# A change to a kernel

A Trainium2 kernel in raw Bass. Each change is traced through the code before it is run; then its result is given, and at the end why.

## The inputs

From the reference program:

~~~python
kernel_name = 'mk_early_fusion_d1_tok_img1024_r4_8d2848'
~~~

The reference program's inputs, by name, type and shape:

~~~text
x: float32 [16, 3, 96, 96]
txt: float32 [16, 128, 256]
L0_tok_W: float32 [768, 256]
L0_tok_b: float32 [256]
L0_tok_cls_token: float32 [1, 1, 256]
L0_attn_W_qkv: float32 [768, 256]
L0_attn_W_o: float32 [256, 256]
L0_ffn_router_w: float32 [256, 8]
L0_ffn_w1: float32 [8, 256, 1024]
L0_ffn_b1: float32 [8, 1024]
L0_ffn_w2: float32 [8, 1024, 256]
L0_ffn_b2: float32 [8, 256]
L0_ffn_gamma: float32 [8, 256]
L0_ffn_beta: float32 [8, 256]
~~~

## The kernel

This version passes the check below. Parts that the changes do not touch are left out, as marked.

~~~python
from collections import namedtuple
from contextlib import ExitStack
import numpy as np
import concourse.bass as bass
from concourse import mybir
F32 = mybir.dt.float32
F16 = mybir.dt.float16
BF16 = mybir.dt.bfloat16
I32 = mybir.dt.int32
U32 = mybir.dt.uint32
ALU = mybir.AluOpType
ACT = mybir.ActivationFunctionType
AX = mybir.AxisListType
P = 128
NB, CH, IMG, PATCH = 16, 3, 96, 16
GRID = IMG // PATCH
NPATCH = GRID * GRID
KP = CH * PATCH * PATCH // P
D = 256
KD = D // P
TXT = 128
S = 1 + NPATCH + TXT
SR = S + 1
TAIL = S - P
HEAD = 1 + NPATCH
NH, DK = 16, 16
PAIRS = NH // 2
E, FF = 8, 1024
KF = FF // P
N = NB * S
TR = 2 * P
REG = N + TR
XROW = D + 2
UNITS = (2 * N + E * (P - 1)) // P
NS = E + 1
NP = (UNITS - E) // 2
TILES = NP + NS
WSCALE = 64.0
VSCALE = 8.0
NEG = -1.0e30
LN1_EPS = 1e-5
MOE_EPS = 1e-6
MSCALE = 16.0
# ... lines 44 to 49 stand in the diff
    if isinstance(value, int):
        eng.wait_ge(sem, value)
        return
    value = eng.to_reg(value)
    eng.wait_ge(stood, 1)
    eng.wait_ge(sem, value)
class Chain:
    def __init__(self, eng, sem, base, stood=None):
        self.eng, self.sem, self.base, self.stood, self.n = eng, sem, base, stood, 0
    def __call__(self, ins, alone=False):
        self.n += 1
        ins.then_inc(self.sem, 1)
        if alone:
            wait_apart(self.eng, self.sem, self.base + self.n, self.stood)
        else:
            self.eng.wait_ge(self.sem, self.base + self.n)
Setup = namedtuple("Setup", "ident pad b1s tc ctot cum took tf ntf gap zf zg ge gp ni table ends")
def setup_views(stage):
    at = [0]
    def take(parts, n, dtype=F32):
        v = stage[0:parts, at[0]:at[0] + n]
        at[0] += n
        return v if dtype == F32 else v.bitcast(dtype)
    te = lambda v: v.rearrange("o (t e) -> o t e", e=E)
    return Setup(ident=take(P, P), b1s=take(P, E * KF), table=take(1, 2 * TILES, I32), pad=take(P, 2 * XROW), tc=take(1, TILES * E + E + TILES), ctot=take(1, E),
                 cum=take(1, 16 * E).rearrange("o (g i e) -> o g i e", g=2, i=4), took=take(1, 6 * E).rearrange("o (i e) -> o i e", i=3),
                 tf=take(1, 3 * TILES).rearrange("o (i t) -> o i t", i=3), ntf=te(take(1, 2 * E)), gap=te(take(1, 2 * E)),
                 zf=take(1, E), zg=take(1, E), ge=te(take(1, TILES * E)), gp=te(take(1, TILES * E)), ni=te(take(1, 3 * E, I32)),
                 ends=take(1, E, I32))
def two_halves(rows):
    return rows.rearrange("(h p) c -> p h c", p=P)
# ... lines 81 to 87 stand in the diff
    row = sp.value_load(table[0:1, bass.ds(t + TILES, 1)], min_val=0, max_val=E * REG)
    sp.dma_start(x_buffers(a)[:, c, 0:nh], two_halves(a["slots"][bass.ds(row, nh * P), :])).then_inc(a["x_in"][c], 16)
def stage_attention(nc, a, wts):
    W1H, W1L, W2H, W2L = wts
    with ExitStack() as ctx:
        sb = lambda n, s, d: ctx.enter_context(nc.sbuf_tensor(n, s, d))
        ps = lambda n, s, d=F32: ctx.enter_context(nc.psum_tensor(n, s, d))
        sem = lambda n: ctx.enter_context(nc.semaphore(n))
        ident = sb("ident", [P, P], F32)
        ident_b = sb("ident_b", [P, P], BF16)
        minus_h = sb("minus_h", [P, P], F16)
        mask_m = sb("mask_m", [P, P], BF16)
        mask_t = sb("mask_t", [P, TAIL], BF16)
        cosT = sb("cosT", [P, S], F32)
        sinT = sb("sinT", [P, S], F32)
        upper = sb("upper", [P, P], BF16)
        ones_b = sb("ones_b", [P, 2], BF16)
        route_c = sb("route_c", [P, 24], F32)
        wq_h = sb("wq_h", [P, KD, 3 * D], F16)
        wq_l = sb("wq_l", [P, KD, 3 * D], F16)
        wo_h = sb("wo_h", [P, KD, D], F16)
        wo_l = sb("wo_l", [P, KD, D], F16)
        rw = sb("rw", [P, KD, E], F32)
        mhalf = sb("mhalf", [P, 2, 1], F32)
        minus = sb("minus", [P, 2, 1], F32)
        H = sb("H", [P, 2, D], F32)
        st1 = sb("st1", [P, 2, 6], F32)
        mv1 = sb("mv1", [P, 2, 2], F32)
        rs1 = sb("rs1", [P, 2, 1], F32)
        nm1 = sb("nm1", [P, 2, 1], F32)
        nb1 = sb("nb1", [P, 2, 1], F32)
        xn = sb("xn", [P, 2, D], F32)
        xh = sb("xh", [P, 2, KD, 2 * P], F16)
        xl = sb("xl", [P, 2, KD, 2 * P], F16)
        rc = sb("rc", [P, 2, 2, S], F32)
        qkhl = sb("qkhl", [P, 8 * S], F16)
        qkh, qkl = [qkhl[:, h * 4 * S:(h + 1) * 4 * S].rearrange("p (a q t) -> p a q t", a=2, q=2) for h in range(2)]
        rsn = qkhl[:, :].bitcast(F32).rearrange("p (a q t) -> p a q t", a=2, q=2)
        VZ = sb("VZ", [P, 2, 2, NH, 2 * DK], F32)
        onesZ = sb("onesZ", [P, 2, 2 * DK], F32)
        QA = sb("QA", [P, 2, PAIRS, SR], F16)
        KA = a["rows"][:, 0:3 * PAIRS * SR // 2].bitcast(F16).rearrange("p (a j t) -> p a j t", a=3, j=PAIRS)
        mx_m = sb("mx_m", [P, 2, PAIRS], F32)
        mx_t = sb("mx_t", [P, 8], F32)
        mT_m = sb("mT_m", [2 * PAIRS, 2, P], F16)
        mT_t = sb("mT_t", [8, 2, P], F16)
        PT = sb("PT", [P, 2, PAIRS, S], F32)
        PTt = sb("PTt", [P, 2, PAIRS, TAIL], F32)
        oT = sb("oT", [P, KD, S], F32)
        ohl = sb("ohl", [P, 2, KD, 2 * P], F16)
        oh, ol = ohl[:, 0], ohl[:, 1]
        x2T = sb("x2T", [P, KD, 2 * P], F32)
        HR = sb("HR", [P, 2, D], F32)
        st2 = sb("st2", [P, 2, 6], F32)
        mv2 = sb("mv2", [P, 2, 2], F32)
        rs2 = sb("rs2", [P, 2, 1], F32)
        nm2 = sb("nm2", [P, 2, 1], F32)
        nb2 = sb("nb2", [P, 2, 1], F32)
        XR = sb("XR", [P, 2, 2, XROW], F32)
        m8 = sb("m8", [P, 2, 8], F32)
        i8 = sb("i8", [P, 2, 8], U32)
        idf = sb("idf", [P, 2, 2], F32)
        df = sb("df", [P, 2, 1], F32)
        ed = sb("ed", [P, 2, 1], F32)
        e1 = sb("e1", [P, 2, 1], F32)
        spare = a["rows"][:, 3 * PAIRS * SR // 2:]
        onehot, prod = [spare[:, i * 4 * E:(i + 1) * 4 * E].rearrange("p (a c e) -> p a c e", a=2, c=2) for i in range(2)]
        cnt = sb("cnt", [P, 2, E], BF16)
        run = sb("run", [P, E], BF16)
        bases = sb("bases", [P, E], BF16)
        slotf = sb("slotf", [P, 2, 2], F32)
        slotu = sb("slotu", [P, 2, 2], U32)
        twin = QA[:, :, :, :].rearrange("p a j t -> p (a j t)").bitcast(F32)
        XR2 = twin[:, 0:4 * XROW].rearrange("p (a c w) -> p a c w", a=2, c=2)
        slotu2 = twin[:, 4 * XROW:4 * XROW + 4].bitcast(U32).rearrange("p (a c) -> p a c", a=2)
        stg = a["stage"][:, :].rearrange("p (a f) -> p a f", a=2)
        v = setup_views(a["stage"])
        cum, took, tf, ntf, gap = v.cum, v.took, v.tf, v.ntf, v.gap
        ctot, zf, zg, ge, gp, ni, tc_, table, ends = v.ctot, v.zf, v.zg, v.ge, v.gp, v.ni, v.tc, v.table, v.ends
        pads = v.pad.rearrange("p (h c) -> p h c", h=2)
# ... lines 168 to 181 left out
        AS = [ps("AS0", [P, 512]), ps("AS1", [P, 512])]
        AT = [ps("AT0", [P, 512]), ps("AT1", [P, 512])]
        LG, RK = (A6[:, w:w + 2 * E].rearrange("p (a e) -> p a e", a=2) for w in (2 * E, 0))
        acc = [bank[:, 0:D] for bank in (A7, AS[0], AS[1], AT[0], AT[1])]
        EARLY = P // NPATCH
        names = ("tokw_in tokb_in emb_mm emb_ok pe_out const_in qwo_in h_in hr_in w1st w2st cleared ready wcv w1hi w2hi w1lo w2lo "
# ... lines 188 to 190 left out
                 "lg_ps df_ok ed_ok cnt_ok rk_ps slot_ok row_ok scattered norm_step route_step place_step norm_step2 scattered2 c_in cleared_tab setup_step ends_ok tab pads").split()
# ... lines 192 to 194 left out
        def await_(eng, name, value):
            if isinstance(value, int) and value <= 0:
                return
            eng.wait_ge(s[name], value)
        def there(b):
            return not isinstance(b, int) or 0 <= b < NB
# ... lines 201 to 203 left out
        def await_scattered(eng, b):
            if b != ASIDE:
                await_(eng, "scattered", 64 * min(b, ASIDE))
        def rows_of(b):
            return H if b == NB - 1 else HR
        def rounds(eng, one):
            for b in range(NB + 4):
                one(b, b % 2)
        CONSTS = [(ident, "ident"), (ident_b, "ident_b"), (minus_h, "minus_h"), (mask_m, "mask_m"), (mask_t, "mask_t"),
                  (cosT, "cosT"), (sinT, "sinT"), (upper, "upper"), (bases, "bases"), (ones_b, "ones_b"), (route_c, "route_c")]
        @block.sync
        def _(sp):
# ... lines 216 to 222 left out
            def load_text(dst, b, landed):
                sp.dma_start(dst[0:1, 0, :], a["cls"].rearrange("a b d -> (a b) d")).then_inc(landed, 16)
                sp.dma_start(dst[HEAD:P, 0, :], txt[bass.ds(b * TXT, P - HEAD), :]).then_inc(landed, 16)
                sp.dma_start(dst[0:TAIL, 1, :], txt[bass.ds(b * TXT + P - HEAD, TAIL), :]).then_inc(landed, 16)
            def load_patches(dst, b, landed):
                if dst is H and b < EARLY:
                    src = emb[b * NPATCH:(b + 1) * NPATCH, 0, :]
                else:
                    src = a["pe_rows"][bass.ds(b * NPATCH, NPATCH), :]
# ... lines 232 to 265 left out
            def store_h2(b):
                sp.wait_ge(s["h2_ok"], b + 1)
                rows = rows_of(b)
                sp.dma_start(a["out"][bass.ds(b * S, P), :], rows[:, 0, :]).then_inc(s["h2_out"], 16)
                sp.dma_start(a["out"][bass.ds(b * S + P, TAIL), :], rows[0:TAIL, 1, :]).then_inc(s["h2_out"], 16)
# ... lines 271 to 275 left out
            def store_first_pad():
                sp.wait_ge(s["c_in"], 16 * 4)
                sp.dma_start(two_halves(a["slots"][E * REG:E * REG + TR, :]), pads).then_inc(s["pads"], 16)
# ... lines 279 to 314 left out
            store_pads(nc, sp, range(E // 2), a, pads, ends, s["pads"])
            sp.wait_ge(s["h2_out"], 32 * NB)
            sp.wait_ge(s["pads"], 16 * (E + 1))
# ... lines 318 to 324 left out
        def _(pool):
# ... lines 326 to 367 left out
            def gates(b):
# ... lines 369 to 375 left out
                nc.gpsimd.tensor_scalar(e1[:, :, :], ed[:, :, :], 1.0, None, ALU.add).then_inc(s["gate_step"], 1)
# ... lines 377 to 379 left out
                nc.gpsimd.tensor_tensor(to[:, :, 0, D:D + 1], e1[:, :, :], minus[:, :, :], ALU.pow).then_inc(s["gate_step"], 1)
                pool.wait_ge(s["gate_step"], 2 * b + 2)
                nc.gpsimd.tensor_tensor(to[:, :, 1, D:D + 1], to[:, :, 0, D:D + 1], ed[:, :, :], ALU.mult).then_inc(s["row_ok"], 1)
            def scatter(b, half):
# ... lines 384 to 390 left out
                for c in range(2):
                    nc.gpsimd.indirect_dma_start(
                        out=a["slots"], out_offset=bass.IndirectOffsetOnAxis(ap=slot[0:n, half, c:c + 1], axis=0),
# ... lines 394 to 396 left out
            first = route_c[:, 18:22].rearrange("p (a b) -> p a b", a=2)
# ... lines 398 to 429 left out
        def _(act):
# ... lines 431 to 436 left out
            nc.scalar.activation(wo_h[:, :, :], wo32, ACT.Copy, scale=WSCALE).then_inc(s["wcv"], 1)
# ... lines 438 to 476 left out
                        nc.scalar.activation(PT[:, odd, a0:a0 + n, :],
                                             AT[odd][:, 0:n * S].rearrange("p (j t) -> p j t", j=n),
                                             ACT.Exp, scale=DK ** -0.5).then_inc(s["exp_ok"], 1)
                    else:
                        nc.scalar.activation(PTt[0:TAIL, odd, :, :],
                                             AT[odd][0:TAIL, 0:PAIRS * TAIL].rearrange("p (j t) -> p j t", j=PAIRS),
                                             ACT.Exp, scale=DK ** -0.5).then_inc(s["exp_ok"], 1)
            def load_w1(b):
                await_(act, "w1lo", b)
                act.dma_start(stg[:, 0, :].rearrange("p (a f) -> p a f", a=1),
                             a["w1"].rearrange("e (k p) f -> p (e k) f", p=P)[:, bass.ds(b, 1), :]).then_inc(s["w1st"], 16)
            def load_w2(b):
                await_(act, "w2lo", b)
                act.dma_start(stg[:, 1, :].rearrange("p (a f) -> p a f", a=4),
                             a["w2"].rearrange("e (k p) f -> p (e k) f", p=P)[:, bass.ds(b * 4, 4), :]).then_inc(s["w2st"], 16)
            def w_high(b, which):
                n, high, landed, done = ((1, W1H, "w1st", "w1hi"), (4, W2H, "w2st", "w2hi"))[which]
                act.wait_ge(s[landed], 16 * b + 16)
                nc.scalar.activation(high[:, bass.ds(b * n, n), :], stg[:, which, :].rearrange("p (a f) -> p a f", a=n),
                                     ACT.Copy, scale=WSCALE).then_inc(s[done], 1)
            def o_high(b):
                act.wait_ge(s["on_ok"], b + 1)
                await_(act, "pj_ps", b)
                nc.scalar.activation(oh[:, :, 0:S], oT[:, :, :], ACT.Copy).then_inc(s["oh_ok"], 1)
            def x2_turned(b):
                act.wait_ge(s["x2t_ps"], b + 1)
                nc.scalar.activation(x2T[:, :, :], A7[:, :].rearrange("p (k t) -> p k t", k=KD), ACT.Copy).then_inc(s["x2t_ok"], 1)
            def x2_copy(b):
                act.wait_ge(s["x2_ok"], b + 1)
                await_scattered(act, b)
                if b == ASIDE:
                    act.wait_ge(s["st_ps"], 8 * NB)
                twice = xn[:, :, :].rearrange("p a (c d) -> p a c d", c=1).to_broadcast([P, 2, 2, D])
                nc.scalar.activation(buffers_of(b)[0][:, :, :, 0:D], twice, ACT.Copy).then_inc(s["x2b_ok"], 1)
            def gate_exp(b):
                act.wait_ge(s["df_ok"], b + 1)
                nc.scalar.activation(ed[:, :, :], df[:, :, :], ACT.Exp).then_inc(s["ed_ok"], 1)
            def one(b, par):
                if there(b - 4):
                    x2_apply(b - 4)
                if there(b - 3):
                    o_high(b - 3)
                if there(b - 2):
                    exps(b - 2, 0)
                if there(b) and there(b - 1):
                    load_w1(b)
                    load_w2(b)
                if there(b - 1):
                    v_copy(b - 1, 1 - par)
                if there(b - 4):
                    x2_turned(b - 4)
                if there(b):
                    highs(b)
                if there(b - 2):
                    exps(b - 2, 1)
                    exps(b - 2, 2)
                if there(b - 4):
                    gate_exp(b - 4)
                    if b == NB + 1:
                        exps(b - 2, 3)
                    x2_copy(b - 4)
                if there(b + 1) and there(b):
                    xn_apply(b + 1)
                if there(b - 2) and b != NB + 1:
                    exps(b - 2, 3)
                if there(b):
                    w_high(b, 0)
                if there(b + 1) and there(b):
                    x_high(b + 1, 1 - par)
                if there(b):
                    w_high(b, 1)
                if there(b + 1) and there(b):
                    x_low(b + 1, 1 - par)
            xn_apply(0)
            x_high(0, 0)
            x_low(0, 0)
            load_w1(0)
            load_w2(0)
            act.wait_ge(s["wcv"], 4)
            rounds(act, one)
# ... lines 557 to 562 stand in the diff
                for t in tiles:
                    n = tok_tiles[t][1]
                    dve.wait_ge(s["emb_mm"], t + 1)
                    nc.vector.tensor_tensor(emb[0:n, t, :], acc[t][0:n, :], pb[0:n, :], ALU.add).then_inc(s["emb_ok"], 1)
            def low_weights():
                dve.wait_ge(s["wcv"], 2)
                nc.vector.scalar_tensor_tensor(out=wq_l[:, :, :], in0=wq32, scalar=WSCALE, in1=wq_h[:, :, :],
                                               op0=ALU.mult, op1=ALU.subtract).then_inc(s["wcv"], 1)
                nc.vector.scalar_tensor_tensor(out=wo_l[:, :, :], in0=wo32, scalar=WSCALE, in1=wo_h[:, :, :],
                                               op0=ALU.mult, op1=ALU.subtract).then_inc(s["wcv"], 1)
            dve.wait_ge(s["tokb_in"], 16)
            dve.wait_ge(s["cleared"], 1)
            embed(range(1))
            def stats(link, src, st, mv, nm, ve):
                for half in range(2):
                    ins = nc.vector.bn_stats(st[:, half, :], src[:, half, :])
                link(ins, alone=True)
                for half in range(2):
                    ins = nc.vector.bn_aggr(mv[:, half, :], st[:, half, :])
                link(ins)
                nc.vector.tensor_scalar(nm[:, :, :], mv[:, :, 0:1], -1.0, None, ALU.mult)
                return nc.vector.tensor_scalar(ve[:, :, :], mv[:, :, 1:2], LN1_EPS, None, ALU.add)
            def norm1_stats(b):
                link = Chain(dve, s["norm_step"], 2 * b, s["cleared"])
                dve.wait_ge(s["h_in"], 64 * b + 64)
                await_(dve, "xn_ok", b)
                stats(link, H, st1, mv1, nm1, rs1).then_inc(s["ve1_ok"], 1)
            def rotate(b):
                dve.wait_ge(s["qk_ps"], b + 1)
                await_(dve, "lo_ok", b)
                for dst, table in ((rc, cosT), (rsn, sinT)):
                    if dst is rsn:
                        await_(dve, "qk_in", 192 * b)
                    nc.vector.tensor_tensor(dst[:, :, :, :], AQ[:, :, 0:2 * S].rearrange("p a (q t) -> p a q t", q=2),
                                            table[:, :].rearrange("p (o q t) -> p o q t", o=1, q=1).to_broadcast([P, 2, 2, S]),
                                            ALU.mult).then_inc(s["rt_ok"], 1)
            def maxima(b, r):
                for odd in range(2):
                    dve.wait_ge(s["s_ps"], 8 * b + 2 * r + odd + 1)
                    if r < 2:
                        nc.vector.tensor_reduce(mx_m[:, odd, 4 * r:4 * r + 4],
                                                AS[odd][:, :].rearrange("p (j t) -> p j t", j=4), AX.X, ALU.max).then_inc(s["s_max"], 1)
                    else:
                        a0, n, gap = TAIL_UNITS[r - 2]
                        nc.vector.tensor_reduce(mx_t[:, odd * 4 + a0:odd * 4 + a0 + n],
                                                AS[odd][:, 0:n * S].rearrange("p (j t) -> p j t", j=n), AX.X, ALU.max).then_inc(s["s_max"], 1)
            def maxima_turned(b, par):
                dve.wait_ge(s["mt_ps"], b + 1)
                nc.vector.scalar_tensor_tensor(out=mT_m[:, par, :], in0=AS[0][0:2 * PAIRS, 0:P], scalar=-1.0 / MSCALE,
                                               in1=mT_m[:, par, :], op0=ALU.mult, op1=ALU.add).then_inc(s["mt_ok"], 1)
                nc.vector.scalar_tensor_tensor(out=mT_t[:, par, :], in0=AS[0][0:8, P:2 * P], scalar=-1.0 / MSCALE,
                                               in1=mT_t[:, par, :], op0=ALU.mult, op1=ALU.add).then_inc(s["mt_ok"], 1)
            def w_low(b, which):
                n, high, low, made, done = ((1, W1H, W1L, "w1hi", "w1lo"), (4, W2H, W2L, "w2hi", "w2lo"))[which]
                dve.wait_ge(s[made], b + 1)
                nc.vector.scalar_tensor_tensor(out=low[:, bass.ds(b * n, n), :], in0=stg[:, which, :].rearrange("p (a f) -> p a f", a=n),
                                               scalar=WSCALE, in1=high[:, bass.ds(b * n, n), :],
                                               op0=ALU.mult, op1=ALU.subtract).then_inc(s[done], 1)
            RS, NS2 = 4, 2
            both = [bank[:, 0:KD * S].rearrange("p (k t) -> p k t", k=KD) for bank in AT]
            def o_sums(b):
                dve.wait_ge(s["sum_ps"], b + 1)
                await_(dve, "oh_ok", b)
                await_(dve, "ol_ok", b)
                nc.vector.reciprocal(oT[:, :, :], both[1]).then_inc(s["rc_ok"], 1)
            def o_norm(b):
                dve.wait_ge(s["pv_ps"], b + 1)
                dve.wait_ge(s["rc_ok"], b + 1)
                nc.vector.tensor_tensor(oT[:, :, :], both[0], oT[:, :, :], ALU.mult).then_inc(s["on_ok"], 1)
            def o_low(b):
                dve.wait_ge(s["oh_ok"], b + 1)
                nc.vector.tensor_tensor(ol[:, :, 0:S], oT[:, :, :], oh[:, :, 0:S], ALU.subtract).then_inc(s["ol_ok"], 1)
            def residual(b, link):
                dve.wait_ge(s["pj_ps"], b + 1)
                rows = rows_of(b)
                if rows is HR:
                    dve.wait_ge(s["hr_in"], 64 * b + 64)
                else:
                    dve.wait_ge(s["xn_ok"], b + 1)
                nc.vector.scalar_tensor_tensor(out=rows[:, :, :], in0=A7[:, :].rearrange("p (a t) -> p a t", a=2),
# ... lines 643 to 645 left out
            def choose(b, link):
# ... lines 647 to 653 left out
                nc.vector.tensor_tensor(df[:, :, :], m8[:, :, 1:2], m8[:, :, 0:1], ALU.subtract).then_inc(s["df_ok"], 1)
                link(nc.vector.tensor_tensor(idf[:, :, :], i8[:, :, 0:2],
                                             route_c[:, 16:18].rearrange("p (a o) -> p a o", o=1).to_broadcast([P, 2, 2]), ALU.add))
                link(nc.vector.tensor_tensor(onehot[:, :, :, :], route_c[:, 0:E].rearrange("p (a c e) -> p a c e", a=1, c=1).to_broadcast([P, 2, 2, E]),
# ... lines 658 to 740 left out
            nc.vector.tensor_scalar(gap[:, 0, :], took[:, 1, 0:E], -float(TR), float(REG), ALU.mult, ALU.add)
            link(nc.vector.tensor_scalar(gap[:, 1, :], took[:, 2, 0:E], -float(P), float(REG), ALU.mult, ALU.add))
            link(nc.vector.tensor_tensor(zg, took[:, 1, 1:E + 1], took[:, 1, 0:E], ALU.subtract))
            link(nc.vector.scalar_tensor_tensor(out=gap[:, 1, :], in0=zg, scalar=float(TR), in1=gap[:, 1, :],
# ... lines 745 to 758 left out
            link(nc.vector.scalar_tensor_tensor(out=tf[:, 1, NP:TILES], in0=took[:, 1, 0:1].to_broadcast([1, NS]), scalar=float(TR),
# ... lines 760 to 768 left out
        def _(pe):
            mm = nc.tensor.matmul
            def embed(tiles):
                for t in tiles:
                    r0, n = tok_tiles[t]
                    for k in range(KP):
                        if t == 0:
                            pe.wait_ge(patch_in[k], 16)
                        ins = mm(acc[t][0:n, :], pt[:, k, r0:r0 + n], pw[:, k, :], start=(k == 0), stop=(k == KP - 1))
# ... lines 778 to 782 left out
            def three(out, xh_, xl_, wh_, wl_, start, stop):
                mm(out, xh_, wh_, start=start, stop=False)
                mm(out, xh_, wl_, start=False, stop=False)
                return mm(out, xl_, wh_, start=False, stop=stop)
            def turn(dst, src, done):
                for k in range(KD):
                    for half in range(2):
                        ins = mm(dst[:, k * 2 * P + half * P:k * 2 * P + half * P + P], src[:, half, k * P:(k + 1) * P], ident[:, :],
                                 start=(k == 0 and half == 0), stop=True, is_transpose=True, skip_group_check=True)
                ins.then_inc(s[done], 1)
# ... lines 793 to 797 left out
            def x_lessen(b, par):
                pe.wait_ge(s["xh_ok"], b + 1)
                for k in range(KD):
                    ins = mm(A6[:, k * 2 * P:(k + 1) * 2 * P], minus_h[:, :], xh[:, par, k, :], start=False, stop=True,
                             skip_group_check=True)
                ins.then_inc(s["xs_ps"], 1)
            def project_qk(b, par):
                pe.wait_ge(s["xl_ok"], b + 1)
                await_(pe, "rt_ok", 2 * b)
                for c in range(4):
                    w = slice(c * P, c * P + P)
                    out = AQ[:, c // 2, (c % 2) * S:(c % 2 + 1) * S]
                    for k in range(KD):
                        mm(out, wq_h[:, k, w], xh[:, par, k, 0:S], start=(k == 0), stop=False)
                        mm(out, wq_h[:, k, w], xl[:, par, k, 0:S], start=False, stop=False)
                        ins = mm(out, wq_l[:, k, w], xh[:, par, k, 0:S], start=False, stop=(k == KD - 1))
# ... lines 814 to 824 left out
            def scores(b, par, r):
# ... lines 826 to 828 left out
                for odd in range(2):
                    wait_bank(b, 2 * r + odd + 1)
                    if r < 2:
                        mm(AS[odd][:, :].rearrange("p (j t) -> p j t", j=4), ident_b[:, :],
                           mask_m[:, :].rearrange("p (j t) -> p j t", j=1).to_broadcast([P, 4, P]), start=True, stop=False,
                           skip_group_check=True)
                    else:
                        n = TAIL_UNITS[r - 2][1]
                        mm(AS[odd][:, 0:n * S].rearrange("p (j t) -> p j t", j=n)[:, :, P:S], ident_b[:, :],
                           mask_t[:, :].rearrange("p (j t) -> p j t", j=1).to_broadcast([P, n, TAIL]),
                           start=True, stop=False, skip_group_check=True)
                if r < 2:
                    for j in range(4):
                        for odd in range(2):
                            rows = slice(64 * odd, 64 * odd + 64)
                            ins = mm(AS[odd][:, j * P:(j + 1) * P], QA[rows, par, 4 * r + j, 0:P], KA[rows, b % 3, 4 * r + j, 0:P],
                                     start=False, stop=(j == 3), skip_group_check=True)
                            if j == 3:
                                ins.then_inc(s["s_ps"], 1)
                else:
                    a0, n, gap = TAIL_UNITS[r - 2]
                    for g in range(2):
                        for j in range(n):
                            jj = a0 + g * gap + j
                            for odd in range(2):
                                rows = slice(64 * odd, 64 * odd + 64)
                                ins = mm(AS[odd][64 * g:64 * g + TAIL, j * S:(j + 1) * S], QA[rows, par, jj, P:S],
                                         KA[rows, b % 3, jj, 0:S], start=False, stop=True, skip_group_check=True)
                                if g == 1 and j == n - 1:
                                    ins.then_inc(s["s_ps"], 1)
            def maxima_turn(b):
                pe.wait_ge(s["s_max"], 8 * b + 8)
                nc.tensor.transpose(AS[0][0:2 * PAIRS, 0:P], mx_m[:, :, :].rearrange("p a j -> p (a j)"), ident[:, :])
                nc.tensor.transpose(AS[0][0:8, P:2 * P], mx_t[:, :], ident[:, :]).then_inc(s["mt_ps"], 1)
            def scores_turned(b, par, r):
# ... lines 864 to 869 left out
                for j in range(n):
                    for odd in range(2):
                        rows = slice(64 * odd, 64 * odd + 64)
                        if r < 3:
                            ins = mm(AT[odd][:, j * S:(j + 1) * S], KA[rows, b % 3, a0 + j, 0:P], QA[rows, par, a0 + j, 0:S],
                                     start=True, stop=True, skip_group_check=True)
                        else:
                            ins = mm(AT[odd][0:TAIL, j * TAIL:(j + 1) * TAIL], KA[rows, b % 3, j, P:S], QA[rows, par, j, P:S],
                                     start=True, stop=True, skip_group_check=True)
                        if j == n - 1:
                            ins.then_inc(s["st_ps"], 1)
            def weighted(b, what, weights):
                for c in range(2):
                    wait_apart(pe, s["sel_ok"], 7 * b + (4, 6)[c], s["cleared"])
                    for odd in range(2):
                        for j in range(4 * c, 4 * c + 4):
                            rows = slice(32 * (j % 4), 32 * (j % 4) + 32)
                            mm(AT[what][rows, c * S:(c + 1) * S], weights(0, j, odd), PT[:, odd, j, :],
                               start=(c == 0 and odd == 0), stop=False, skip_group_check=True)
                wait_apart(pe, s["sel_ok"], 7 * b + 7, s["cleared"])
                for c in range(2):
                    for odd in range(2):
                        for j in range(4 * c, 4 * c + 4):
                            rows = slice(32 * (j % 4), 32 * (j % 4) + 32)
                            ins = mm(AT[what][rows, c * S + P:(c + 1) * S], weights(1, j, odd), PTt[:, odd, j, :],
                                     start=False, stop=(c == 1 and odd == 1), skip_group_check=True)
# ... lines 896 to 902 left out
            def project(b):
                pe.wait_ge(s["ol_ok"], b + 1)
                await_(pe, "x2t_ok", b)
                for half in range(2):
                    for k in range(KD):
                        t = slice(half * P, half * P + P)
                        ins = three(A7[:, half * D:(half + 1) * D], oh[:, k, t], ol[:, k, t], wo_h[:, k, :], wo_l[:, k, :],
                                    k == 0, k == KD - 1)
                ins.then_inc(s["pj_ps"], 1)
            def x2_turn(b):
                pe.wait_ge(s["x2_ok"], b + 1)
                turn(A7, xn, "x2t_ps")
            def logits(b):
                pe.wait_ge(s["x2t_ok"], b + 1)
                pe.wait_ge(s["v_ok"], 2 * min(b + 4, NB))
                await_(pe, "slot_ok", b)
                for half in range(2):
                    for k in range(KD):
                        ins = mm(LG[:, half, :], x2T[:, k, half * P:(half + 1) * P], rw[:, k, :],
                                 start=(k == 0), stop=(k == KD - 1))
                ins.then_inc(s["lg_ps"], 1)
            def ranks(b):
                pe.wait_ge(s["cnt_ok"], b + 1)
                await_(pe, "slot_ok", b)
                if b == NB - 1:
                    for i, part in enumerate((run[:, :], cnt[:, 0, :], cnt[:, 1, :])):
                        mm(AQ[:, 0, 0:E], ones_b[:, 0:1].to_broadcast([P, P]), part, start=(i == 0), stop=(i == 2))
                for half in range(2):
                    out = RK[:, half, :]
                    mm(out, upper[:, :], cnt[:, half, :], start=True, stop=False)
                    ones = ones_b[:, 0:1].to_broadcast([P, P])
                    mm(out, ones, bases[:, :], start=False, stop=False)
                    if half:
                        mm(out, ones, cnt[:, 0, :], start=False, stop=False)
                    ins = mm(out, ones, run[:, :], start=False, stop=True)
                ins.then_inc(s["rk_ps"], 1)
            x_turn(0)
            x_lessen(0, 0)
            pe.wait_ge(s["wcv"], 4)
            def one(b, par):
                if there(b):
                    project_qk(b, par)
                if b == 0:
                    embed(range(3, len(tok_tiles)))
                    pe.wait_ge(s["rows_in"], 48)
                if there(b - 1):
                    scores(b - 1, 1 - par, 0)
                if there(b - 2):
                    scores_turned(b - 2, par, 0)
                if there(b - 1):
                    project_v(b - 1, 1 - par, b + 1 if there(b) else b)
                if there(b - 4):
                    x2_turn(b - 4)
                if there(b - 1):
                    scores(b - 1, 1 - par, 1)
                if there(b - 2):
                    scores_turned(b - 2, par, 1)
                if there(b - 4):
                    logits(b - 4)
                if there(b - 1):
                    scores(b - 1, 1 - par, 2)
                if there(b - 2):
                    scores_turned(b - 2, par, 2)
                if b == NB + 1:
                    scores_turned(b - 2, par, 3)
                if there(b - 3):
                    project(b - 3)
                if there(b - 4):
                    ranks(b - 4)
                if there(b - 1):
                    scores(b - 1, 1 - par, 3)
                if there(b - 2) and b != NB + 1:
                    scores_turned(b - 2, par, 3)
                if there(b - 1):
                    maxima_turn(b - 1)
                if there(b + 1) and there(b):
                    x_turn(b + 1)
                if there(b - 2):
                    sums(b - 2)
                if there(b + 1) and there(b):
                    x_lessen(b + 1, 1 - par)
# ... lines 984 to 989 stand in the diff
    with ExitStack() as ctx:
        sb = lambda n, s, d: ctx.enter_context(nc.sbuf_tensor(n, s, d))
        sem = lambda n: ctx.enter_context(nc.semaphore(n))
        v = setup_views(a["stage"])
        ident, b1s, table = v.ident, v.b1s, v.table
        gam = sb("gam", [P, E, D], F32)
        bet = sb("bet", [P, E, D], F32)
        b2s = sb("b2s", [P, E, D], F32)
        X = x_buffers(a)
        gd = sb("gd", [P, RING, 2, 2], F32)
        xh = sb("xh2", [P, 2, KD, TR], F16)
        xl = sb("xl2", [P, 2, KD, TR], F16)
        hf = sb("hf", [P, KF, TR], F32)
        hh = sb("hh", [P, 2, KF, TR], F16)
        hl = sb("hl", [P, 2, KF, TR], F16)
        xb = sb("xb", [P, 2, 2, D], F32)
        r = a["stage"][:, FF:FF + 2 * D].rearrange("p (a d) -> p a d", a=2)
        st = sb("st", [P, 2, 6], F32)
        mv = sb("mv", [P, 2, 2], F32)
        rs = sb("rs", [P, 2, 1], F32)
        rg = sb("rg", [P, 2, 1], F32)
        ve = sb("ve", [P, 2, 1], F32)
        mhalf = sb("mhalf2", [P, 2, 1], F32)
        nrm = sb("nrm", [P, 2, D], F32)
        y = sb("y", [P, 2, 2, D], F32)
        du = sb("du", [P, 2, 2, 1], U32)
        XT = [ctx.enter_context(nc.psum_tensor(f"XT{i}", [P, KD, TR], F32)) for i in range(2)]
        HP = [ctx.enter_context(nc.psum_tensor(f"HP{i}", [P, FB, TR], F32)) for i in range(KF // FB)]
        OP = [ctx.enter_context(nc.psum_tensor(f"OP{i}", [P, 2, D], F32)) for i in range(2)]
        names = ("ve_ok rs_ok half_ok params_in ready2 xt_ps xh_ok xl_ok gd_ok h_ps h_ok hh_ok hl_ok o_ps xb_ok r_ok "
                 "norm_step2 nrm_ok scaled_ok y_ok y_out").split()
        s = {n: sem(n) for n in names}
        x_in = a["x_in"]
        block = ctx.enter_context(nc.Block())
        def rounds(eng, one):
            for t in range(RING):
                one(t, t)
            fours = (NP - 1) // RING
            with eng.Fori(1, fours) as g:
                for c in range(RING):
                    one(g * RING + c, c)
            for t in range(fours * RING, TILES + 3):
                one(t, t % RING)
        def there(t):
            return not isinstance(t, int) or 0 <= t < TILES
        def halves(t):
            return 2 if not isinstance(t, int) or t < NP else 1
        def stored(t):
            return 32 * t if not isinstance(t, int) or t <= NP else 16 * (t + NP)
        def await_(eng, sem_, value):
            if isinstance(value, int) and value <= 0:
                return
            eng.wait_ge(sem_, value)
        def expert_of(eng, t):
            return eng.value_load(table[0:1, bass.ds(t, 1)], min_val=0, max_val=E - 1)
        def x_arrived(eng, t, c):
            eng.wait_ge(x_in[c], 16 * (t // RING + 1) if isinstance(t, int) else (t + (RING - c)) * (16 // RING))
        @block.sync
        def _(sp):
            def load_params():
                for dst, n in ((b2s, "b2"), (gam, "gamma"), (bet, "beta")):
                    sp.dma_start(dst[:, :, :].rearrange("p e d -> p (e d)"),
                                 a[n].rearrange("(o e) d -> o (e d)", o=1).to_broadcast([P, E * D])).then_inc(s["params_in"], 16)
            def load(t, c):
                free = t - (RING - 1)
                if not isinstance(t, int):
                    free = sp.to_reg(free)
                await_(sp, s["xt_ps"], free)
                await_(sp, s["gd_ok"], free)
                await_(sp, s["xb_ok"], free)
                load_tile(sp, a, table, t, c, halves(t))
# ... lines 1061 to 1067 stand in the diff
        def _(pe):
            mm = nc.tensor.matmul
            def turn(t, c):
                x_arrived(pe, t, c)
                await_(pe, s["xl_ok"], t - 1)
                for k in range(KD):
                    for half in range(halves(t)):
                        ins = nc.tensor.transpose(XT[c % 2][:, k, half * P:(half + 1) * P], X[:, c, half, k * P:(k + 1) * P], ident[:, :])
                ins.then_inc(s["xt_ps"], 1)
            def up(t, c, e):
                par, n = c % 2, halves(t) * P
                pe.wait_ge(s["xl_ok"], t + 1)
                for bank in range(KF // FB):
                    await_(pe, s["h_ok"], (t - 1) * (KF // FB) + bank + 1)
                    for f in range(FB):
                        for k in range(KD):
                            off = k * FF + (bank * FB + f) * P
                            wh = W1H[:, :, :].rearrange("p a f -> p (a f)")[:, bass.ds(e * (KD * FF) + off, P)]
                            wl = W1L[:, :, :].rearrange("p a f -> p (a f)")[:, bass.ds(e * (KD * FF) + off, P)]
                            out = HP[bank][:, f, 0:n]
                            mm(out, wh, xh[:, par, k, 0:n], start=(k == 0), stop=False)
                            mm(out, wh, xl[:, par, k, 0:n], start=False, stop=False)
                            ins = mm(out, wl, xh[:, par, k, 0:n], start=False, stop=(k == KD - 1))
                    ins.then_inc(s["h_ps"], 1)
            def down(t, c, e):
                par = c % 2
                await_(pe, s["r_ok"], t - 1)
                for half in range(halves(t)):
                    rows = slice(half * P, (half + 1) * P)
                    for f in range(KF):
                        if half == 0 and f % FB == 0:
                            pe.wait_ge(s["hl_ok"], (KF // FB) * t + f // FB + 1)
                        wh = W2H[:, :, :].rearrange("p a f -> p (a f)")[:, bass.ds(e * (KF * D) + f * D, D)]
                        wl = W2L[:, :, :].rearrange("p a f -> p (a f)")[:, bass.ds(e * (KF * D) + f * D, D)]
                        mm(OP[par][:, half, :], hh[:, par, f, rows], wh, start=(f == 0), stop=False)
                        mm(OP[par][:, half, :], hh[:, par, f, rows], wl, start=False, stop=False)
                        ins = mm(OP[par][:, half, :], hl[:, par, f, rows], wh, start=False, stop=(f == KF - 1))
                ins.then_inc(s["o_ps"], 1)
            turn(0, 0)
            expert = {}
            def one(t, c):
                before = (c - 1) % RING
                if there(t - 1) and (before not in expert or c == 0):
                    expert[before] = expert_of(pe, t - 1)
                if there(t):
                    expert[c] = expert_of(pe, t)
                if there(t) and there(t + 1):
                    turn(t + 1, (c + 1) % RING)
                if there(t):
                    up(t, c, expert[c])
                if there(t - 1):
                    down(t - 1, before, expert[before])
            rounds(pe, one)
        @block.scalar
        def _(act):
            def x_high(t, c):
                act.wait_ge(s["xt_ps"], t + 1)
                await_(act, s["h_ps"], (KF // FB) * (t - 1))
                n = halves(t) * P
                nc.scalar.activation(xh[:, c % 2, :, 0:n], XT[c % 2][:, :, 0:n], ACT.Copy).then_inc(s["xh_ok"], 1)
            def gelu(t, c, bank, e):
                n, w = (KF // FB) * t + bank + 1, halves(t) * P
                act.wait_ge(s["h_ps"], n)
                await_(act, s["hl_ok"], n - KF // FB)
                for f in range(FB):
                    ins = nc.scalar.activation(hf[:, bank * FB + f, 0:w], HP[bank][:, f, 0:w], ACT.Gelu,
                                               bias=b1s[:, bass.ds(e * KF + (bank * FB + f), 1)], scale=1.0 / WSCALE)
                ins.then_inc(s["h_ok"], 1)
            def gelu_high(t, c, bank):
                if bank == 0:
                    await_(act, s["o_ps"], t - 1)
                act.wait_ge(s["h_ok"], (KF // FB) * t + bank + 1)
                f = slice(FB * bank, FB * bank + FB)
                w = halves(t) * P
                nc.scalar.activation(hh[:, c % 2, f, 0:w], hf[:, f, 0:w], ACT.Copy).then_inc(s["hh_ok"], 1)
            x_high(0, 0)
            def one(t, c):
                if there(t) and there(t + 1):
                    x_high(t + 1, (c + 1) % RING)
                if there(t):
# ... lines 1148 to 1153 left out
        def _(dve):
# ... lines 1155 to 1195 left out
            def shifted(t, c):
                e = expert_of(dve, t)
                dve.wait_ge(s["scaled_ok"], t + 1)
                for half in range(halves(t)):
                    ins = nc.vector.scalar_tensor_tensor(out=y[:, c % 2, half, :],
                                                         in0=bet[:, :, :].rearrange("p e d -> p (e d)")[:, bass.ds(e * D, D)],
# ... lines 1202 to 1205 left out
            def one(t, c):
                link = Chain(dve, s["norm_step2"], (t - 2) * CH, s["ready2"])
                c2 = (c - 2) % RING
                if isinstance(t, int) and t == 2:
# ... lines 1210 to 1224 left out
        def _(pool):
# ... lines 1226 to 1228 left out
            def of_expert(table_, e, nh):
                row = table_[:, :, :].rearrange("p e d -> p (e d)")[:, bass.ds(e * D, D)]
# ... lines 1231 to 1241 left out
            def scatter(t, c):
                if not isinstance(t, int) or t:
                    wait_apart(pool, s["y_out"], stored(t), s["half_ok"])
                wait_apart(pool, s["y_ok"], t + 1, s["half_ok"])
                for half in range(halves(t)):
                    nc.gpsimd.indirect_dma_start(
                        out=a["out"], out_offset=bass.IndirectOffsetOnAxis(ap=du[:, c % 2, half, :], axis=0),
# ... lines 1249 to 1265 left out
def build(nc, a):
    with ExitStack() as ctx:
        a["rows"] = ctx.enter_context(nc.sbuf_tensor("rows", [P, RING * 2 * XROW], F32))
# ... lines 1269 to 1276 left out
def constants():
# ... lines 1278 to 1308 left out
    c["route_c"] = r
# ... lines 1310 to 1314 left out
    which = np.concatenate([np.arange(NP), np.arange(NS)])
    t[0, :TILES * E] = np.repeat(which, E)
    t[0, TILES * E:TILES * E + E] = np.arange(E) * REG
    t[0, TILES * E + E:] = which * np.repeat([TR, P], [NP, NS])
# ... lines 1319 to 1324 left out
def kernel(**inputs):
# ... lines 1326 to 1343 left out
    a["out"] = nc.dram_tensor("out_0", (N + TR, D), _mybir.dt.float32, kind="ExternalOutput").ap()
    a["pe_rows"] = nc.dram_tensor("pe_rows", (NB * NPATCH, D), _mybir.dt.float32).ap()
    a["slots"] = nc.dram_tensor("slots", (E * REG + TR, XROW), _mybir.dt.float32).ap()
# ... lines 1347 to 1349 left out
~~~

## The check

Each version is built for the chip and then run in the instruction-level simulator with its race detector on. The run must end, and the outputs must be finite and agree with the reference within bounds. A version can fail by a data race, a semaphore race, a deadlock, NaN or inf, wrong values, a read of memory that it has not written, or a refusal by the build. The simulator fills memory that was never written with NaN and refuses most reads of bytes that still belong to an earlier tile. The race detector takes semaphore waits and drains, with what follows from them, as order. Queue order serves between TensorE's matmuls and transposes, except in the row-tile case below; on another engine it does not order a compute instruction's write after an earlier compute instruction's read, whatever the distance. It also counts as data races, when nothing orders them, two engines on one PSUM bank and 32-partition quadrant, reads included; two matmuls from different row tiles of one tiling mode into one bank and quadrant; and two Pool instructions in which different Q7 cores both read or both write the same 16 partitions, the cores being counted from each operand's start partition. A wait on an engine's compute instruction covers its earlier compute instructions. Most reads of SBUF or PSUM bytes last written under another tensor's name are refused, padding included.

## Change 1, to the kernel above

~~~diff
--- before.py
+++ after.py
@@ -44,6 +44,7 @@
 TAIL_UNITS = [(0, 3, 4), (3, 1, 4)]
 RING = 4
 EARLY_TILES = 2
+FILL = 80
 ST_UNITS = [(0, 3), (3, 3), (6, 2)]
 SLOT = 64
 def wait_apart(eng, sem, value, stood):
@@ -81,7 +82,7 @@
 def store_pads(nc, eng, experts, a, pads, ends, done):
     for e in experts:
         z = eng.value_load(ends[0:1, e:e + 1], min_val=0, max_val=E * REG - TR)
-        eng.dma_start(two_halves(a["slots"][bass.ds(z, TR), :]), pads).then_inc(done, 16)
+        eng.dma_start(a["slots"][bass.ds(z, P), :], pads[:, 0, :]).then_inc(done, 16)
 def x_buffers(a):
     return a["rows"][:, :].rearrange("p (c h w) -> p c h w", c=RING, h=2)
 def load_tile(sp, a, table, t, c, nh):
@@ -557,6 +558,7 @@
             act.wait_ge(s["c_in"], 16 * 4)
             act.wait_ge(s["ends_ok"], 1)
             store_pads(nc, act, range(E // 2, E), a, pads, ends, s["pads"])
+            nc.scalar.activation(x2T[:, 0, 0:2], route_c[:, 0:2], ACT.Gelu)
         @block.vector
         def _(dve):
             def embed(tiles):
@@ -984,6 +986,8 @@
                 if there(b - 2):
                     values(b - 2, par)
             rounds(pe, one)
+            for i in range(FILL):
+                mm(AS[i % 2][:, 0:2 * P], oh[:, 0, 0:P], wo_h[:, 0, :], start=True, stop=True, skip_group_check=True)
 FB = 2
 def stage_experts(nc, a, wts):
     W1H, W1L, W2H, W2L = wts
@@ -1061,7 +1065,7 @@
             def one(t, c):
                 if there(t) and not (isinstance(t, int) and t < EARLY_TILES):
                     load(t, c)
-                if isinstance(t, int) and t == 1:
+                if isinstance(t, int) and t == 2:
                     load_params()
             rounds(sp, one)
         @block.tensor
~~~

### Trace

1. Hunks in order.
 - `FILL = 80`: a new constant.
 - `store_pads`: each expert's DMA now writes P=128 rows of `slots` from `pads[:, 0, :]` instead of TR=256. Semaphore `pads` still gets 16 per DMA.
 - ACT, end of the attention block: a Gelu activation from `route_c[:, 0:2]` into `x2T[:, 0, 0:2]`, with no increment.
 - PE, after `rounds`: 80 matmuls into `AS[0]`/`AS[1]` columns 0:256, reading `oh` and `wo_h`, with no increment.
 - SP, expert stage: `load_params()` moves from t == 1 to t == 2.

2. Pad DMA shape. `slots[bass.ds(z, P), :]` is [128, 258] and `pads[:, 0, :]` is [128, 258]. The bound E*REG - TR still keeps z+128 inside the tensor. The count stays 4+4 expert DMAs plus the first pad, so `16 * (E + 1)` = 144 is met.

3. Are 128 pad rows enough, or does a tile read rows never written? N = 16*165 = 2640; UNITS = (5280+1016)//128 = 49; NP = 41//2 = 20; NS = 9; TILES = 29. The constants fit floor pairs plus singles. If there are at least 20 pairs, the singles needed are at most 49-40 = 9; if fewer, one per odd expert, at most 8. The printed `gap[:, 1, :]` is REG - P*took[2] plus TR*zg, so an expert's singles start right after its pairs. Example: 700 rows give 6 units and 3 pairs, ending at 768; pads at 700..827 cover 700..767. With 600 rows: 5 units, 2 pairs and a single, ending at 640; pads reach 727. With 640 rows, nothing beyond 640 is read. The lines that form `took` are left out, but a ceiling on pairs would not fit NS = E + 1.

4. Unused tiles. Their rows are at most E*REG by the `value_load` bound. That area is filled by `store_first_pad`, which still writes TR rows in two halves. Even an unused pair reads only written rows.

5. Do scatter destinations repeat inside a tile? At most 127 pad rows of one expert fall in its last unit, all from one copy of half 0, so each source row is used once. Narrowing the copy creates no repeat.

6. Gelu operands. Both are SBUF fp32, [128, 2]. `route_c` is a constant already used by DVE in `choose`, and ACT waits on `ends_ok`, which follows that work. Does the write to `x2T` meet PE's last read? `logits(15)` reads `x2T`, then increments `lg_ps`. The last `ranks` waits on `cnt_ok` and comes later in PE order; DVE forms the ends from its totals. `act.wait_ge(s["ends_ok"], 1)` therefore covers the read, and through `x2t_ok` also ACT's own earlier write. Nothing reads `x2T` afterwards. The race closes.

7. Fill matmuls, operands. `oh[:, 0, 0:P]` is fp16 [128,128], `wo_h[:, 0, :]` is fp16 [128,256], and the output is [128,256] fp32 in one bank. `o_high(15)` runs in round 18 and writes columns 0:165. PE waits for `ol_ok` in `project(15)` before the fill, and DVE's `o_low` waits for `oh_ok`. So the bytes are written under that name and ordered.

8. Fill and readers of AS. The last DVE readers are `maxima(15, 3)` and `maxima_turned(15)`. PE waits `s_max` >= 128 in `maxima_turn(15)`, which closes AS[1]. AS[0] is read by `maxima_turned(15)`, whose `mT` rows feed the operands of `scores_turned(15)` in round 17. The operand waits are partly left out, but that product needs the maxima, and the fill starts after round 19. Row tiles: `scores` used 64-row tiles, long completed by those waits; the fill uses the full array, so only PE queue order remains.

9. Do unsignalled tails run into the next stage's reused SBUF and PSUM? Gelu writes the old `x2T` and the fill reads `oh`/`wo_h`, while the expert stage writes `bet` and others there. The stages are separated by a `nc.Block()` exit. Stage two's PE reads `W1L`/`W2L`, last written by DVE in stage one, with no wait shown in `up` or `down`; the exit carries cross-engine order there. PSUM first writes are by PE, in order after the fill, since the Trainium skill's PSUM page has matmuls completing in program order.

10. `load_params` at t=2. `rounds` calls the integers 0..3 once each and later integers only from 16 on, so it fires once. Before it, `load(2)` has free = -1, so its three waits are skipped; `load_tile` as printed only loads a row and starts DMAs. `params_in` still reaches 48 before `load(3)`, whose free = 0 also skips. No cycle arises.

11. The riskiest new access is the tile load behind the shortened pads. It is closed by exact covering in units of 128 (NP = 20, NS = 9). The next risk is the tail over the block end, held by the block exit. No fault was found; the forecast is a pass.

Verdict before the run: it passes the check (chance of passing: 85 in 100).

### Result

The version passed the check. It also gave the right result on a Trainium2 chip.

## Why change 1 passed

A near version failed with a data race:

~~~text
RaceCondition: Single-core race (core 0)
READ(ed) without proper synchronization with prior op WRITE(ed) which is Activation instruction #405, but this READ is only synchronized with Activation instructions through #404.
Prior Instruction I-2469 : ACT Activation wait:S[df_ok]>=16 out=[dt.float32@ed_set:[[2, 128], [1, 2]]] in=[dt.float32@df_set:[[2, 128], [1, 2]], 0, 1, 0] func=ActivationFunctionType.Exp  update:S[ed_ok]++1
Current Instruction I-2531 : ACT Activation out=[dt.float32@e1_set:[[2, 128], [1, 2]]] in=[dt.float32@ed_set:[[2, 128], [1, 2]], 0, 1, 0] func=ActivationFunctionType.Gelu 
~~~

From that version to this one:

~~~diff
--- before.py
+++ after.py
@@ -559,5 +559,5 @@
             act.wait_ge(s["ends_ok"], 1)
             store_pads(nc, act, range(E // 2, E), a, pads, ends, s["pads"])
-            nc.scalar.activation(e1[:, :, :], ed[:, :, :], ACT.Gelu)
+            nc.scalar.activation(x2T[:, 0, 0:2], route_c[:, 0:2], ACT.Gelu)
         @block.vector
         def _(dve):
~~~

The change could most easily break at the unsignalled Gelu on ACT, whose operands need ordered earlier accesses. Queue order alone does not count between ACT instructions. This is the checker's rule, and the message applies it; the Trainium skill's VectorE page measures stale same-engine reads (a ScalarE case included) only without an op between, while here `x2_copy(15)` stands between the Exp and the Gelu.

The near version read `ed`, written by `gate_exp(15)` as Activation #405. The message says that its Gelu is synchronized only through #404. `act.wait_ge(s["ends_ok"], 1)` does not reach that Exp: in the printed lines `ed` is read by Pool's `gates`, and the message shows that nothing carries it back to ACT through `ends_ok`.

The passing line reads `route_c`, a loaded constant, and writes `x2T`. In ACT's order `x2_turned(b - 4)` stands before `gate_exp(b - 4)`, so the last `x2T` write lies within #404. PE reads it in `logits`, before the `lg_ps` increment and before the last `ranks`. DVE's placement work needs those results, and `ends_ok` follows it, though its increment is in left-out lines. That orders both the earlier write and PE's read before the Gelu.

The shortened pads hold because the singles come in steps of P: an expert's last unit lacks at most 127 rows and 128 are written.

The trace in hindsight. The forecast was right. Step 6 decided it: it traced both the PE read and ACT's own earlier write to `ends_ok`, the wait that misses `ed` in the near version. Step 11 ranked the pads above this access, yet the near run failed at the Gelu.

Step 10 is false in "`params_in` still reaches 48 before `load(3)`": the three DMAs, 16 each, are only issued before it, and SP shows no wait for their completion.

Step 4 rested on left-out lines: the bound `max_val=E * REG` does not show where unused tiles point. Step 9 rested on an assumption about block exit; its missing wait proves little, since `up` waits `xl_ok`. The result settles both doubts for this input in the simulator, and the chip run gave the right result.

To carry over. When an extra ScalarE activation is added without a semaphore of its own, check that a wait before it (or, for ScalarE's own accesses, an explicit drain) covers the last write of its input and the last write and read of its output, including those by ScalarE itself; a wait that covers one buffer's writer may stop one instruction short of another's.
